# A change to a kernel

A Trainium2 kernel in raw Bass. Each change is traced through the code before it is run; then its result is given, and at the end why.

## The inputs

From the reference program:

~~~python
kernel_name = 'mk_gnn_resnorm_d1_gnn_r32_6c48cc'
~~~

The reference program's inputs, by name, type and shape:

~~~text
x: float32 [3125, 128]
src: int32 [100000]
dst: int32 [100000]
L0_gnn_Wq: float32 [2, 128, 128]
L0_gnn_bq: float32 [2, 128]
L0_gnn_Wk: float32 [2, 128, 128]
L0_gnn_bk: float32 [2, 128]
L0_gnn_Wv: float32 [2, 128, 128]
L0_gnn_bv: float32 [2, 128]
L0_gnn_Wo: float32 [2, 128, 128]
L0_gnn_bo: float32 [2, 128]
L0_gnn_Wpos: float32 [2, 128, 128]
L0_gnn_bpos: float32 [2, 128]
L0_gnn_Wdeg: float32 [2, 1, 128]
L0_gnn_bdeg: float32 [2, 128]
L0_gnn_ln1_g: float32 [2, 128]
L0_gnn_ln1_b: float32 [2, 128]
L0_gnn_ln2_g: float32 [2, 128]
L0_gnn_ln2_b: float32 [2, 128]
L0_gnn_W1: float32 [2, 128, 512]
L0_gnn_b1: float32 [2, 512]
L0_gnn_W2: float32 [2, 512, 128]
L0_gnn_b2: float32 [2, 128]
~~~

## The kernel

This version passes the check below. Parts that the changes do not touch are left out, as marked.

~~~python
import math
import numpy as np
import concourse.bass as bass
from concourse import mybir
from contextlib import ExitStack
F32 = mybir.dt.float32
BF16 = mybir.dt.bfloat16
I32 = mybir.dt.int32
ALU = mybir.AluOpType
ACT = mybir.ActivationFunctionType
AX = mybir.AxisListType
N, E, D, H, L, FF = 3125, 100000, 128, 8, 2, 512
HD = D // H
P = 128
NT = -(-N // P)
NLAST = N - (NT - 1) * P
GC = 8
GE = GC * P
WHOLE = E // GE
SECOND = GE // 2
FIRST = E - WHOLE * GE - SECOND
NG = WHOLE + 2
MW = D + H
SLOTS = 4
ROWS = 3
TURN = 2 * ROWS
UN = 5
TURN_OF_DVE = 4
NU = NT // UN
FC = FF // P
LO = 64
HI = -(-N // (2 * LO)) * 2
ER = E // P
EREST = E - P * ER
HB = 28
NHB = -(-E // (P * HB))
EC = NHB * HB
HOTS = 3
ROWS_AT = 3
FOLD_AT = 5
STATS_AT = 3
SCALES_AT = 5
QKV_AT = 9
ZT_BY = NHB - 3
EARLY_KV = 8
EARLY_AT = NHB - EARLY_KV
TAB_PIECES = (0, 6, 12, 18, 22, NT)
FIRST_SLOT, SLOT_END = 18, 42
NSLOT = SLOT_END - FIRST_SLOT
TAIL = 1
PAD = 16
EPS = 1e-5
CLIP = 50.0
SCALE = float(HD) ** 0.5
MEAN_DEG = (E + N) / N
TOFF = 32
FAR = 1 << 20
MAXPAIRS = NG * NT
WORD_BITS = 12
WORD = 1 << WORD_BITS
assert MAXPAIRS + TOFF < WORD and MAXPAIRS * WORD < 1 << 24
assert 2 * SLOT_END % TURN == 0 and 2 * SLOT_END + 10 < NG and 2 * FIRST_SLOT % TURN_OF_DVE == 0 and 2 * SLOT_END % TURN_OF_DVE == 0 and 2 * PAD >= NSLOT and NT % UN == 0 and 0 < FIRST <= SECOND and HB % 2 == 0 and ER < EC and NG % SLOTS == 3
def gnn_program(nc, x_d, src_d, dst_d, W, out_d):
    ctx = ExitStack()
    with ctx:
        def sb(name, shape, dt=F32):
            return ctx.enter_context(nc.sbuf_tensor(name, shape, dt))
        def sem(name):
            return ctx.enter_context(nc.semaphore(name))
        def spread(ap, axis, n):
            new = ap.unsqueeze(axis)
            shape = list(new.shape)
            shape[axis] = n
            return new.broadcast_to(shape)
        def sems(name, n=L):
            return [sem(f"{name}{i}") for i in range(n)]
        x = sb("x", [P, NT, D])
        qkv = sb("qkv", [P, NT, 3 * D])
# ... lines 79 to 87 left out
        hotT = sb("hotT", [P, 2, GE], BF16)
# ... lines 89 to 144 left out
        def row_buf(k, dt=F32):
            return kv_flat[0:NG, k * GE:(k + 1) * GE].bitcast(dt) if dt != F32 else kv_flat[0:NG, k * GE:(k + 1) * GE]
# ... lines 147 to 157 left out
        def carve(at, *shape):
            names = " ".join(f"d{k}" for k in range(len(shape)))
            sizes = {f"d{k}": n for k, n in enumerate(shape)}
            return qf[:, at:at + math.prod(shape)].rearrange(f"p ({names}) -> p {names}", **sizes)
        hot_lo = [carve(i * LO * HB, HB, LO) for i in range(HOTS)]
        hot_hi = [carve(HOTS * LO * HB + i * HI * HB, HB, HI) for i in range(HOTS)]
        lo_ref = sb("lo_ref", [P, LO // 2, 2], BF16)[:, :, :]
        count_bufs = [kv_flat[:, 3 * GE + i * EC:3 * GE + (i + 1) * EC] for i in range(3)]
        lo_i, hi_i = (buf.bitcast(I32) for buf in count_bufs[0:2])
        src_lo = count_bufs[2].bitcast(BF16).rearrange("p (c two) -> p c two", two=2)
        src_hi = hotT[:, :, :].rearrange("p b e -> p (b e)")[:, 0:2 * EC].rearrange("p (c two) -> p c two", two=2)
        src_ci = prod[:, 0:EC].bitcast(I32)
        zT_all = acc[:, :, 0:D]
        self_dots, self_ok, self_clip, self_scores = (
            msg[:, 0, :, :].rearrange("p c n -> p (c n)")[:, k * NT * H:(k + 1) * NT * H] for k in range(4))
        hid_slot = sb("hid_slot", [P, FF])
        ag, agT, x2, x3, z1T, z2, z2T = ([one[:, :]] for one in one_of_each.values())
        z1 = [z[:, 0, :]]
        x2_of = [x2[0], x2_odd[:, :]]
        hid = [hid_slot[:, :]]
        ps = ctx.enter_context(nc.psum_tensor("ps", [P, 8, 512], F32))
        qd = ps[:, 0:2, :].rearrange("p b n -> p (b n)")
        agg = ps[:, 2, 0:MW]
        lanes = ps[:, 3, 0:P]
        shares = ps[:, 7, 0:GC * H].rearrange("p (c h) -> p c h", h=H)
        cnt = ps[:, 4, 0:2 * HI]
        tp_first = [ps[:, u, 0:P] for u in range(2)]
        kv_banks = (2, 3, 5, 6, 0, 1)
        kv_first = ([ps[:, kv_banks[t // 2], t % 2 * 2 * D:(t % 2 + 1) * 2 * D] for t in range(EARLY_KV)] +
                    [ps[:, kv_banks[(t - EARLY_KV + 4) % 6], 0:2 * D] for t in range(EARLY_KV, NT)])
        def bank(b, n):
            return ps[:, b, 0:n]
        in_slot = {"agT": bank(5, P), "o": bank(5, P), "z1T": bank(5, P), "h": [ps[:, 6, c * P:(c + 1) * P] for c in range(FC)],
                   "y": bank(6, P), "z2T": bank(4, P), "qkv": bank(4, 3 * D)}
        in_tail = {"agT": bank(7, P), "o": bank(1, P), "z1T": bank(7, P), "h": [bank(2 + c, P) for c in range(FC)],
                   "y": bank(0, P), "z2T": bank(7, P), "kv": bank(3, 2 * D), "q": bank(6, D)}
        q_first = [ps[:, t // 4 % 4, t % 4 * D:(t % 4 + 1) * D] for t in range(NT)]
        kv_tab = [nc.dram_tensor(f"kv_tab{l}", [NT * P, 2 * D], F32) for l in range(L)]
        out_tab = nc.dram_tensor("out_tab", [NT * P, D], F32)
        pad_clear = sem("pad_clear")
        rows_clear = sem("rows_clear")
        refs_done = sem("refs_done")
        consts = sem("consts")
        src_in = sem("src_in")
        edges_in = sem("edges_in")
        x_clear = sem("x_clear")
        x_in = sem("x_in")
        raw_in = sems("raw_in")
        kept_in = sems("kept_in")
        chain = sem("chain")
        src_rows = sem("src_rows")
        rows_T = sem("rows_T")
        cols_read = sem("cols_read")
        hot_ready = sem("hot_ready")
        hot_used = sem("hot_used")
# ... lines 213 to 251 left out
        prod_done = sems("prod_done")
# ... lines 253 to 255 left out
        exp_done = sems("exp_done")
# ... lines 257 to 264 left out
        agT_ps = sems("agT_ps")
# ... lines 266 to 296 left out
        NCONST = 14
        RAW_LOADS = 16
        KEPT_LOADS = 4
        def pair_words(eng, base):
            read = {}
            def word(d):
                if d not in read:
                    w = eng.value_load(pair_tab[0:1, bass.ds(base + d + 2, 1)], min_val=0, max_val=MAXPAIRS * WORD + WORD - 1)
                    least = 0 if isinstance(base, int) and base + d < 0 else 1
                    read[d] = (eng.snap((w >> WORD_BITS).with_bounds(min_val=least, max_val=MAXPAIRS)),
                               eng.snap((w & (WORD - 1)).with_bounds(min_val=1, max_val=MAXPAIRS + TOFF)))
                return read[d]
            return word
        def tile_of(eng, pr, shift):
            return eng.snap((pr + TOFF - shift).with_bounds(min_val=0, max_val=NT - 1))
        def after(eng, semaphore, n):
            if not isinstance(n, int) or n > 0:
                eng.wait_ge(semaphore, n)
        def chunks_of(g):
            return -(-edges_of(g)[1] // P) if isinstance(g, int) else GC
        def edges_of(g):
            row = NG - 1 - g
            return ((0, FIRST), (FIRST, SECOND))[row] if row < 2 else (FIRST + SECOND + (row - 2) * GE, GE)
        def runs(slot, back):
            return slot is not None and (not isinstance(slot, int) or 0 <= slot - back < NSLOT)
        def slot_at(g):
            return g // 2 - FIRST_SLOT
        def slot_tile(eng, j):
            t = eng.value_load(slot_tab[0:1, bass.ds(j, 1)], min_val=0, max_val=NT - 1)
            return eng.snap(t.with_bounds(min_val=0, max_val=NT - 1))
        def tail_start(eng):
            t = eng.value_load(slot_tab[0:1, NSLOT:NSLOT + 1], min_val=0, max_val=NT - TAIL)
            return eng.snap(t.with_bounds(min_val=0, max_val=NT - TAIL))
        def settle(eng):
            eng.wait_ge(consts, NCONST)
        def wait_for_number(eng, semaphore, n):
            eng.wait_ge(semaphore, n)
            eng.sem_inc(numbers_read, 1)
        def slots_less_tiles(eng):
            return eng.value_load(slot_tab[0:1, NSLOT + 1:NSLOT + 2], min_val=NSLOT - NT + TAIL, max_val=NSLOT)
        def early_number(eng, done):
            return eng.snap(done + slots_less_tiles(eng))
        def early_tile(eng, done):
            return eng.snap((NT - 1 - done).with_bounds(min_val=0, max_val=NT - 1))
        def tail_number(eng):
            return eng.snap(slots_less_tiles(eng) + (NT - TAIL))
        def at(t):
            return bass.ds(t, 1)
        def transposed_by(k):
            return 0 if k <= QKV_AT else min(NT, -(-NT * (k - QKV_AT) // (ZT_BY - QKV_AT)))
# ... lines 347 to 360 left out
                def load(to, what, done=raw_in):
                    sp.dma_start(to, what).then_inc(done[l], 16)
# ... lines 363 to 383 left out
                def store(t, s):
                    if l < L - 1:
                        to = kv_tab[l + 1][t * P:(t + 1) * P, :] if isinstance(t, int) else kv_tab[l + 1][bass.ds(t * P, P), :]
                        sp.dma_start(to, qkv[:, at(t), D:3 * D].rearrange("p o d -> p (o d)")).then_inc(row_out[l], 16)
                    else:
                        to = out_d[t * P:(t + 1) * P, :] if isinstance(t, int) else out_tab[bass.ds(t * P, P), :]
                        sp.dma_start(to, z2[s]).then_inc(row_out[l], 16)
                def stored(n):
                    if not isinstance(n, int) or n > 0:
                        wait_for_number(sp, row_out[l], 16 * n)
                def ready(n):
                    wait_for_number(sp, next_done if l < L - 1 else z2_done[l], n)
# ... lines 396 to 426 left out
        def _(pool):
# ... lines 428 to 454 left out
            for l in range(L):
# ... lines 456 to 461 left out
                for g in range(NG):
# ... lines 463 to 467 left out
                    for c in range(chunks_of(g)):
                        pool.indirect_dma_start(kv[:, u, c, :], None, kv_tab[l][:, :],
                                                bass.IndirectOffsetOnAxis(ap=src_idx[:, c, at(g)], axis=0)).then_inc(kv_in[l][u], 16)
        @block.scalar
        def _(act):
            links = [0]
            def link(ins):
                links[0] += 1
                ins.then_inc(act_chain, 1)
                act.wait_ge(act_chain, links[0])
            def stats_sd():
                act.wait_ge(mv_done, 3)
                nc.scalar.activation(sd[:, :], var[:, :], ACT.Sqrt, bias=eps_col[:, :]).then_inc(sd_done, 1)
            def normalise(t):
                after(act, tp_done, t - UN + 1)
                nc.scalar.activation(z[:, t % UN, :], x[:, t, :], ACT.Identity,
                                     bias=nmr[:, at(t)], scale=rstd[:, at(t)]).then_inc(z_done, 1)
# ... lines 485 to 497 left out
            def fold_cols(l):
                act.wait_ge(f_ps, 3 * l + 1)
                nc.scalar.activation(posT, ps[:, 5, 0:P], ACT.Copy).then_inc(f_act, 1)
                link(nc.scalar.activation(cvec[:, 0:1], ps[:, 5, P:P + 1], ACT.Identity, bias=vecs[:, l, 4:5]))
                link(nc.scalar.activation(cvec[:, 1:2], cvec[:, 0:1], ACT.Identity, bias=vecs[:, l, 5:6]))
                nc.scalar.activation(c_bc, shared[:, :], ACT.Copy, scale=cvec[:, 1:2])
                nc.scalar.activation(wd_bc, ones[:, :], ACT.Copy, scale=vecs[:, l, 6:7]).then_inc(f_act, 1)
            def fold_scaled(l):
                act.wait_ge(f_ps, 3 * l + 2)
                nc.scalar.activation(w_scaled, ps[:, 6, 0:3 * D], ACT.Copy, scale=vecs[:, l, 0:1]).then_inc(f_act, 1)
            def fold_kept(l):
                act.wait_ge(f_ps, 3 * l + 3)
                nc.scalar.activation(wfold[:, l, :], ps[:, 7, 0:3 * D], ACT.Copy)
                nc.scalar.activation(degw[:, l, :], ps[:, 5, 0:3 * D], ACT.Copy)
                nc.scalar.activation(b1f[:, l, :], ps[:, 6, 0:FC], ACT.Copy)
                nc.scalar.activation(w1g[:, l, :], w1, ACT.Copy, scale=vecs[:, l, 2:3]).then_inc(f_done, 1)
# ... lines 514 to 526 left out
            for l in range(L):
                def copy_agT(n, s, banks):
                    act.wait_ge(agT_ps[l], n + 1)
                    nc.scalar.activation(agT[s], banks["agT"], ACT.Copy).then_inc(agT_done[l], 1)
                def inverse_root(n, s, which, moments, log, scale):
                    act.wait_ge(moments, n + 1)
                    nc.scalar.activation(spot[:, s, which, 8:9], spot[:, s, which, 7:8], ACT.Ln, bias=eps_col[:, :]).then_inc(log, 1)
                    act.wait_ge(log, n + 1)
                    nc.scalar.activation(spot[:, s, which, 9:10], spot[:, s, which, 8:9], ACT.Exp, scale=-0.5).then_inc(scale, 1)
                def scale_x2(n, s):
                    inverse_root(n, s, 0, x2_moments[l], x2_log[l], x2_scale[l])
                def scale_x3(n, s):
                    inverse_root(n, s, 1, x3_moments[l], x3_log[l], x3_scale[l])
                def copy_z1T(n, s, banks):
                    act.wait_ge(z1T_ps[l], n + 1)
                    nc.scalar.activation(z1T[s], banks["z1T"], ACT.Copy).then_inc(z1T_done[l], 1)
                def gelu(n, s, banks):
                    act.wait_ge(h_ps[l], n + 1)
                    for c in range(FC):
                        last = nc.scalar.activation(hid[s][:, c * P:(c + 1) * P], banks["h"][c], ACT.Gelu, bias=b1f[:, l, c:c + 1])
                    last.then_inc(h_done[l], 1)
                def copy_z2T(n, s, banks):
                    if l < L - 1:
                        act.wait_ge(z2T_ps, n + 1)
                        nc.scalar.activation(z2T[s], banks["z2T"], ACT.Identity, bias=1.0).then_inc(z2T_done, 1)
                def gelu_only():
                    nc.scalar.preload_act_table_set("gelu_and_others")
                def log_and_exp():
                    nc.scalar.preload_act_table_set("natural_log_exp_and_others")
# ... lines 556 to 558 left out
                for i in range(NU):
                    tb = slice(UN * i, UN * i + UN)
                    if l == 0:
                        act.wait_ge(qkv_done, UN * i + UN)
                    nc.scalar.activation(q_parts[:, tb, 0:D], qkv[:, tb, 0:D], ACT.Copy).then_inc(q_part[0], 1)
                for i in range(NU):
                    tb = slice(UN * i, UN * i + UN)
# ... lines 566 to 573 left out
                def one_hots(word, d, r, n):
                    a = word(d - 1)[0]
                    b, shift = word(d)
                    act.wait_ge(rows_in[l][r], 16 * (n + 1))
                    with act.Fori(a, b) as pr:
                        t = tile_of(act, pr, shift)
                        act.wait_ge(hotT_ready[l], pr + 1)
                        nc.scalar.activation(dist[:, :], dst_rows[:, r, :], ACT.Abs, bias=neg_node[:, at(t)]).then_inc(dist_done[l], 1)
                        act.wait_ge(dist_done[l], pr + 1)
                        act.wait_ge(hotT_used[l], pr + 1)
                        nc.scalar.activation(hotT[:, bass.ds(pr % 2, 1), :], dist[:, :], ACT.Relu, bias=1.0, scale=-1.0).then_inc(hotT_ready[l], 1)
                def weights(u, g):
                    act.wait_ge(att_done[l], g + 1)
                    nch = chunks_of(g)
                    scores = att[:, 0:nch * H].rearrange("p (c h) -> p c h", h=H)
                    nc.scalar.activation(msg[:, u % 2, 0:nch, D:MW], scores, ACT.Exp, scale=1.0 / SCALE)
                    nc.scalar.activation(shares[:, 0:nch, :], scores, ACT.Exp, scale=1.0 / SCALE).then_inc(exp_done[l], 1)
                act.wait_ge(self_att, l + 1)
                nc.scalar.activation(acc[:, :, D:MW], self_scores.rearrange("p (t h) -> p t h", h=H), ACT.Exp,
                                     scale=1.0 / SCALE).then_inc(self_exp, 1)
                word = pair_words(act, 0)
                one_hots(word, 0, 0, 0)
                if l == 0:
                    fold_kept(1)
                one_hots(word, 1, 1, 0)
                def edge_group(word, d, g, u, r, n, slot=None):
                    even, odd = (slot is not None and u % 2 == k for k in (0, 1))
                    if even and runs(slot, 1):
                        copy_z1T(slot - 1, 0, in_slot)
                    if even and runs(slot, 2):
                        scale_x3(slot - 2, 0)
                    weights(u, g)
                    if odd and runs(slot, 0):
                        scale_x2(slot, 0)
                    if even and runs(slot, 1):
                        gelu_only()
                        gelu(slot - 1, 0, in_slot)
                    if even and runs(slot, 2):
                        copy_z2T(slot - 2, 0, in_slot)
                    if even and runs(slot, 0):
                        copy_agT(slot, 0, in_slot)
                    if even and runs(slot, 1):
                        log_and_exp()
                    if not isinstance(g, int) or g + 2 < NG:
                        one_hots(word, d + 2, r, n)
                for g in range(TURN):
                    edge_group(word, g, g, g, (g + 2) % ROWS, (g + 2) // ROWS)
                with act.Fori(1, 2 * FIRST_SLOT // TURN) as i:
                    word = pair_words(act, TURN * i)
                    for u in range(TURN):
                        edge_group(word, u, TURN * i + u, u, (u + 2) % ROWS, TURN // ROWS * i + (u + 2) // ROWS)
                word = pair_words(act, 0)
                for g in range(2 * FIRST_SLOT, 2 * FIRST_SLOT + TURN):
                    edge_group(word, g, g, g, (g + 2) % ROWS, (g + 2) // ROWS, slot=slot_at(g))
                with act.Fori(2 * FIRST_SLOT // TURN + 1, 2 * SLOT_END // TURN) as i:
                    word = pair_words(act, TURN * i)
                    number = act.snap((TURN // 2 * i - FIRST_SLOT).with_bounds(min_val=TURN // 2, max_val=NSLOT - TURN // 2))
                    for u in range(TURN):
                        edge_group(word, u, TURN * i + u, u, (u + 2) % ROWS, TURN // ROWS * i + (u + 2) // ROWS, slot=number + u // 2)
                word = pair_words(act, 0)
# ... lines 634 to 658 left out
        def _(dve):
            links = [0]
            def link(ins):
                links[0] += 1
                ins.then_inc(chain, 1)
                dve.wait_ge(chain, links[0])
            def tile_stats(t):
                nc.vector.bn_stats(stats[:, at(t), :], x[:, at(t), :]).then_inc(st_done, 1)
            def variance():
                dve.wait_ge(st_done, NT)
                nc.vector.tensor_tensor(half_gap[:, :], stats[:, :, 1], stats[:, :, 4], ALU.subtract)
                nc.vector.tensor_tensor(mean2[:, :], stats[:, :, 1], stats[:, :, 4], ALU.add)
                nc.vector.tensor_tensor(sq_dev[:, :], stats[:, :, 2], stats[:, :, 5], ALU.add).then_inc(mv_done, 1)
                dve.wait_ge(mv_done, 1)
                nc.vector.scalar_tensor_tensor(out=gap2[:, :], in0=half_gap[:, :], scalar=0.25, in1=half_gap[:, :],
                                               op0=ALU.mult, op1=ALU.mult).then_inc(mv_done, 1)
                dve.wait_ge(mv_done, 2)
                nc.vector.scalar_tensor_tensor(out=var[:, :], in0=sq_dev[:, :], scalar=1.0 / D, in1=gap2[:, :],
                                               op0=ALU.mult, op1=ALU.add).then_inc(mv_done, 1)
            def scales():
                dve.wait_ge(sd_done, 1)
                nc.vector.reciprocal(rstd[:, :], sd[:, :]).then_inc(rstd_done, 1)
                dve.wait_ge(rstd_done, 1)
                link(nc.vector.scalar_tensor_tensor(out=nmr[:, :], in0=mean2[:, :], scalar=-0.5, in1=rstd[:, :],
                                                    op0=ALU.mult, op1=ALU.mult))
                nc.vector.tensor_scalar(nmr[:, :], nmr[:, :], 1.0, None, ALU.add).then_inc(nmr_done, 1)
# ... lines 685 to 696 left out
            def hot_block(k):
                dve.wait_ge(hot_used, k + 1)
                for hots, parts, n in ((hot_lo, src_lo, LO), (hot_hi, src_hi, HI)):
                    last = nc.vector.tensor_tensor(hots[k % HOTS].rearrange("p c (n two) -> p c n two", two=2),
                                                   spread(lo_ref[:, 0:n // 2, :], 1, HB),
                                                   spread(parts[:, k * HB:(k + 1) * HB, :], 2, n // 2), ALU.is_equal)
                last.then_inc(hot_ready, 1)
            def tile_counts():
                dve.wait_ge(src_rows, 2)
                nc.vector.tensor_reduce(ext[:, 0:1], dst_f, AX.X, ALU.min).then_inc(ext_ready, 1)
                dve.wait_ge(dst_away, 1)
                link(nc.vector.tensor_reduce(ext[:, 1:2], dst_back, AX.X, ALU.min))
                dve.wait_ge(ext_ready, 1)
                link(nc.vector.tensor_scalar(ext[:, 1:2], ext[:, 1:2], -1.0, float(N - 1), ALU.mult, ALU.add))
                link(nc.vector.tensor_copy(ext_i[:, :], ext[:, :]))
                link(nc.vector.tensor_single_scalar(ext_t[:, :], ext_i[:, :], 7, ALU.arith_shift_right))
                link(nc.vector.tensor_copy(tiles[:, :], ext_t[:, :]))
                nc.vector.scalar_tensor_tensor(out=npair[:, :], in0=tiles[:, 1:2], scalar=1.0, in1=tiles[:, 0:1],
                                               op0=ALU.add, op1=ALU.subtract).then_inc(npair_ready, 1)
# ... lines 716 to 741 left out
            def pair_words_out():
                dve.wait_ge(pair_ps, 1)
                first_ps, count_ps, tile_ps = (ps[0:1, 7, 128 * k:128 * k + NG] for k in (1, 2, 3))
                link(nc.vector.memset(pair_f[:, 2, :], float(TOFF)))
                link(nc.vector.tensor_copy(pair_f[:, 0, 2:], first_ps))
                link(nc.vector.tensor_tensor(pair_f[:, 1, 2:], pair_f[:, 0, 2:], count_ps, ALU.add))
                link(nc.vector.scalar_tensor_tensor(out=pair_f[:, 0, 2:], in0=pair_f[:, 0, 2:], scalar=float(TOFF), in1=tile_ps,
                                                    op0=ALU.add, op1=ALU.subtract))
                link(nc.vector.scalar_tensor_tensor(out=pair_f[:, 2, 2:], in0=pair_f[:, 1, 2:], scalar=float(WORD), in1=pair_f[:, 0, 2:],
                                                    op0=ALU.mult, op1=ALU.add))
                link(nc.vector.tensor_copy(pair_tab[:, :], pair_f[:, 2, :]))
                slot_words_out()
# ... lines 754 to 778 left out
            for t in range(NT):
                dve.wait_ge(qkv_ps, t + 1)
                nc.vector.scalar_tensor_tensor(out=qkv[:, t, D:3 * D], in0=degw[:, 0, D:3 * D], scalar=degn[:, t:t + 1],
                                               in1=kv_first[t], op0=ALU.mult, op1=ALU.add).then_inc(kv_done, 1)
            tile_counts()
            for t in range(NT):
                dve.wait_ge(q_ps, t // 4 + 1)
                nc.vector.scalar_tensor_tensor(out=qkv[:, t, 0:D], in0=degw[:, 0, 0:D], scalar=degn[:, t:t + 1],
                                               in1=q_first[t], op0=ALU.mult, op1=ALU.add).then_inc(qkv_done, 1)
                if t == UN:
                    pair_words_out()
            dve.wait_ge(tab_ready, 1)
            for l in range(L):
                def blocks():
                    return dve.Fori(0, NU)
                def rest(tb):
                    return acc[:, tb, 0:D]
                with blocks() as i:
# ... lines 797 to 800 left out
                    nc.vector.tensor_tensor(prod[:, 0:UN * D].rearrange("p (t d) -> p t d", d=D), qkv[:, tb, 0:D],
                                            qkv[:, tb, D:2 * D], ALU.mult).then_inc(self_prod, 1)
                    dve.wait_ge(q_part[0], l * NU + i + 1)
                    nc.vector.tensor_tensor(rest(tb), qkv[:, tb, 0:D], q_parts[:, tb, 0:D], ALU.subtract).then_inc(q_rest, 1)
                    dve.wait_ge(self_prod, l * NU + i + 1)
                    nc.vector.tensor_reduce(self_dots[:, bass.ds(UN * H * i, UN * H)],
# ... lines 807 to 810 left out
                dve.wait_ge(self_mask, l + 1)
                nc.vector.tensor_tensor(self_scores, self_clip, self_ok, ALU.mult).then_inc(self_att, 1)
                with blocks() as i:
                    tb = bass.ds(UN * i, UN)
# ... lines 815 to 818 left out
                with blocks() as i:
                    tb = bass.ds(UN * i, UN)
                    nc.vector.tensor_tensor(acc[:, tb, 0:D].rearrange("p t (h d) -> p t h d", d=HD),
                                            qkv[:, tb, 2 * D:3 * D].rearrange("p t (h d) -> p t h d", d=HD),
                                            spread(acc[:, tb, D:MW], 3, HD), ALU.mult).then_inc(self_msg, 1)
                dve.wait_ge(self_msg, l * NU + NU)
                dve.wait_ge(f_done, L)
                link(nc.vector.tensor_copy(lanes, lane_row[:, :]))
                dve.sem_inc(evac_done[l], 2)
                def evacuate(end, shift):
                    t = tile_of(dve, end - 1, shift)
                    dve.wait_ge(agg_done[l], end)
                    dve.wait_ge(evac_done[l], end + 1)
                    nc.vector.tensor_tensor(acc[:, at(t), :], acc[:, at(t), :],
                                            agg.unsqueeze(1), ALU.add).then_inc(evac_done[l], 1)
                def one_hot(u, g, t, done):
                    nch = chunks_of(g)
                    nc.vector.scalar_tensor_tensor(out=hot[:, u % 2, 0:nch, :], in0=dst_col[:, 0:nch, at(g)].broadcast_to([P, nch, P]),
                                                   scalar=neg_base[:, at(t)], in1=spread(lanes, 1, nch),
                                                   op0=ALU.add, op1=ALU.is_equal).then_inc(done[l], 1)
                def further_tiles(u, g, a, b, shift):
                    with dve.If(b > a + 1):
                        with dve.Fori(a + 1, b) as pr:
                            dve.wait_ge(agg_done[l], pr)
                            one_hot(u, g, tile_of(dve, pr, shift), hot_more)
                            evacuate(pr, shift)
                x_in_l = x if l == 0 else x1
                def share_out(t, n, s):
                    nc.vector.reciprocal(rsum[:, s, :], acc[:, at(t), D:MW].rearrange("p o h -> p (o h)")).then_inc(rs_done[l], 1)
                    dve.wait_ge(rs_done[l], n + 1)
                    nc.vector.tensor_tensor(ag[s].rearrange("p (h d) -> p h d", d=HD),
                                            acc[:, at(t), 0:D].rearrange("p o (h d) -> p (o h) d", d=HD),
                                            spread(rsum[:, s, :], 2, HD), ALU.mult).then_inc(ag_done[l], 1)
                def moments(n, s, which, source, summed, stats_done, moments_done):
                    settle(dve)
                    dve.wait_ge(summed, n + 1)
                    nc.vector.bn_stats(spot[:, s, which, 0:6], source).then_inc(stats_done, 1)
                    settle(dve)
                    dve.wait_ge(stats_done, n + 1)
                    nc.vector.bn_aggr(spot[:, s, which, 6:8], spot[:, s, which, 0:6]).then_inc(moments_done, 1)
                def add_attention(t, n, s, banks, x2s):
                    dve.wait_ge(o_ps[l], n + 1)
                    nc.vector.tensor_tensor(x2s.unsqueeze(1), x_in_l[:, at(t), :], banks["o"].unsqueeze(1), ALU.add).then_inc(x2_sum[l], 1)
                    moments(n, s, 0, x2s, x2_sum[l], x2_stats[l], x2_moments[l])
                def normalise_x2(n, s, x2s):
                    dve.wait_ge(x2_scale[l], n + 1)
                    nc.vector.tensor_scalar(z1[s], x2s, spot[:, s, 0, 6:7], spot[:, s, 0, 9:10],
                                            ALU.subtract, ALU.mult).then_inc(z1_done[l], 1)
                def add_ffn(t, n, s, banks, x2s):
                    dve.wait_ge(y_ps[l], n + 1)
                    if l < L - 1:
                        nc.vector.tensor_tensor(x1[:, at(t), :], x2s.unsqueeze(1), banks["y"].unsqueeze(1), ALU.add).then_inc(x3_sum[l], 1)
                        moments(n, s, 1, x1[:, at(t), :].rearrange("p o d -> p (o d)"), x3_sum[l], x3_stats[l], x3_moments[l])
                    else:
                        nc.vector.tensor_tensor(x3[s], x2s, banks["y"], ALU.add).then_inc(x3_sum[l], 1)
                        dve.wait_ge(x3_sum[l], n + 1)
                        nc.vector.tensor_tensor(x3[s].unsqueeze(1), x3[s].unsqueeze(1), x[:, at(t), :], ALU.add).then_inc(x3_first, 1)
                        moments(n, s, 1, x3[s], x3_first, x3_stats[l], x3_moments[l])
                def normalise_x3(t, n, s, before=None):
                    dve.wait_ge(x3_scale[l], n + 1)
                    if l < L - 1:
                        source = x1[:, at(t), :]
                    else:
                        source = x3[s].unsqueeze(1)
                        before = n if before is None else before
                        if not isinstance(before, int) or before > 0:
                            dve.wait_ge(row_out[l], 16 * before)
                    nc.vector.tensor_scalar(z2[s].unsqueeze(1), source, spot[:, s, 1, 6:7], spot[:, s, 1, 9:10],
                                            ALU.subtract, ALU.mult).then_inc(z2_done[l], 1)
                def next_row(t, n, s, banks, before=None):
                    if l < L - 1:
                        dve.wait_ge(next_ps, n + 1)
                        before = n if before is None else before
                        if not isinstance(before, int) or before > 0:
                            dve.wait_ge(row_out[l], 16 * before)
                        nc.vector.scalar_tensor_tensor(out=qkv[:, at(t), :], in0=degw[:, l + 1, :].unsqueeze(1), scalar=degn[:, at(t)],
                                                       in1=banks["qkv"].unsqueeze(1), op0=ALU.mult, op1=ALU.add).then_inc(next_done, 1)
                def edge_group(u, i, g, word, d, ahead=True, slot=None):
                    half = msg[:, u % 2, :, :]
                    b, shift = word(d)
                    even, odd = (slot is not None and u % 2 == k for k in (0, 1))
                    nch = chunks_of(g)
                    full, scores = nch * P, nch * H
                    a, last_shift = word(d - 1)
                    one_hot(u, g, tile_of(dve, a, shift), hot_done)
                    dve.wait_ge(kv_in[l][u], 16 * (GC * i + nch))
                    dve.wait_ge(hotT_used[l], b + 2)
                    nc.vector.tensor_tensor(prod[:, 0:full].rearrange("p (c d) -> p c d", d=D), kv[:, u, 0:nch, 0:D],
                                            qd[:, 0:full].rearrange("p (c d) -> p c d", d=D), ALU.mult).then_inc(prod_done[l], 1)
                    if runs(slot, 0):
                        current = slot_tile(dve, slot)
                    if odd and runs(slot, 1):
                        passed = slot_tile(dve, slot - 1)
                    if runs(slot, 2):
                        finished = slot_tile(dve, slot - 2)
                    this, other = (x2_of[(u // 2 + k) % 2] for k in (0, 1))
                    dve.wait_ge(prod_done[l], g + 1)
                    nc.vector.tensor_reduce(dots[:, 0:scores], prod[:, 0:full].rearrange("p (n d) -> p n d", d=HD), AX.X, ALU.add).then_inc(dot_done[l], 1)
                    dve.wait_ge(dot_done[l], g + 1)
                    nc.vector.tensor_tensor(not_nan[:, 0:scores], dots[:, 0:scores], dots[:, 0:scores], ALU.is_equal).then_inc(hot_more[l], 1)
                    nc.vector.tensor_scalar(clipped[:, 0:scores], dots[:, 0:scores], CLIP * SCALE, -CLIP * SCALE, ALU.min, ALU.max).then_inc(mask_done[l], 1)
                    dve.wait_ge(mask_done[l], g + 1)
                    nc.vector.tensor_tensor(att[:, 0:scores], clipped[:, 0:scores], not_nan[:, 0:scores], ALU.mult).then_inc(att_done[l], 1)
                    if even and runs(slot, 2):
                        normalise_x3(finished, slot - 2, 0)
                    if odd and runs(slot, 0):
                        add_attention(current, slot, 0, in_slot, this)
                    if odd and runs(slot, 2):
                        next_row(finished, slot - 2, 0, in_slot)
                    opened = isinstance(g, int) and g == 0
                    if not opened:
                        further_tiles(u + 1, g - 1, word(d - 2)[0], a, last_shift)
                    if even and runs(slot, 0):
                        dve.wait_ge(evac_done[l], a + 1)
                        share_out(current, slot, 0)
                    if ahead:
                        word(d + 1)
                    dve.wait_ge(exp_done[l], g + 1)
                    nc.vector.tensor_tensor(half[:, 0:nch, 0:D].rearrange("p c (h d) -> p c h d", d=HD),
                                            kv[:, u, 0:nch, D:2 * D].rearrange("p c (h d) -> p c h d", d=HD),
                                            spread(shares[:, 0:nch, :], 3, HD), ALU.mult).then_inc(msg_done[l], 1)
                    if even and runs(slot, 0):
                        dve.wait_ge(ag_done[l], slot + 1)
                    if not opened:
                        evacuate(a, last_shift)
                    if odd and runs(slot, 1):
                        add_ffn(passed, slot - 1, 0, in_slot, other)
                    if odd and runs(slot, 0):
                        normalise_x2(slot, 0, this)
                word = pair_words(dve, 0)
                for g in range(SLOTS):
                    edge_group(g, 0, g, word, g)
                with dve.Fori(1, 2 * FIRST_SLOT // SLOTS) as i:
                    word = pair_words(dve, SLOTS * i)
                    for u in range(SLOTS):
                        edge_group(u, i, SLOTS * i + u, word, u, ahead=u < SLOTS - 1)
                word = pair_words(dve, 0)
                for g in range(2 * FIRST_SLOT, 2 * FIRST_SLOT + TURN_OF_DVE):
                    edge_group(g % SLOTS, g // SLOTS, g, word, g, slot=slot_at(g))
# ... lines 958 to 996 left out
                if l < L - 1:
                    for ready, banked, done, a, b in ((1, in_tail["kv"], next_done, D, 3 * D),
# ... lines 999 to 1002 left out
                        nc.vector.scalar_tensor_tensor(out=qkv[:, 0, a:b], in0=degw[:, l + 1, a:b], scalar=degn[:, 0:1],
                                                       in1=banked, op0=ALU.mult, op1=ALU.add).then_inc(done, 1)
                if l < L - 1:
                    dve.wait_ge(next_done, n + TAIL)
# ... lines 1007 to 1009 left out
        def _(pe):
            MM = nc.tensor.matmul
# ... lines 1012 to 1014 left out
            def count(k):
                pe.wait_ge(hot_ready, k + 1)
                for c in range(0, HB, 2):
                    last = MM(cnt, hot_lo[k % HOTS][:, c:c + 2, :], hot_hi[k % HOTS][:, c:c + 2, :], start=False, stop=True, skip_group_check=True)
                last.then_inc(hot_used, 1)
            def row_transposes():
                pe.wait_ge(src_rows, 2)
                pe.wait_ge(consts, NCONST)
                for which, bank in ((src_f, 0), (dst_f, 2)):
                    for c in range(GC):
                        last = MM(ps[:, bank + c // 4, (c % 4) * NG:(c % 4 + 1) * NG], which[:, c * P:(c + 1) * P], mirror[:, :], start=True, stop=True)
                    last.then_inc(rows_T, 1)
            def pair_sums():
                pe.wait_ge(consts, NCONST)
                pe.wait_ge(npair_ready, 1)
                MM(ps[0:1, 7, 128:128 + NG], npair[:, :], opened_before[:, :], start=True, stop=True)
                MM(ps[0:1, 7, 256:256 + NG], npair[:, :], mirror[:, :], start=True, stop=True)
                MM(ps[0:1, 7, 384:384 + NG], tiles[:, 0:1], mirror[:, :], start=True, stop=True)
                MM(ps[0:1, 7, 0:NG], tiles[:, 1:2], mirror[:, :], start=True, stop=True).then_inc(pair_ps, 1)
            def fold_transpose(l):
                pe.wait_ge(raw_in[l], 16 * RAW_LOADS)
                pe.wait_ge(consts, NCONST)
                after(pe, f_done, l)
                for out, what in ((ps[:, 5, 0:P], ident[:, :]), (ps[:, 5, P:P + 1], vecs[:, l, 1:2])):
                    MM(out, wpos, what, start=True, stop=False)
                    last = MM(out, ident[:, :], what, start=False, stop=True)
                last.then_inc(f_ps, 1)
            def fold_weights(l):
                pe.wait_ge(f_act, 3 * l + 1)
                MM(ps[:, 6, 0:3 * D], posT, wqkv, start=True, stop=True).then_inc(f_ps, 1)
            def fold_centre(l):
                pe.wait_ge(f_act, 3 * l + 2)
                pe.wait_ge(f_act, 3 * l + 3)
                MM(ps[:, 7, 0:3 * D], centre[:, :], w_scaled, start=True, stop=False)
                MM(ps[:, 7, 0:3 * D], c_bc, wqkv, start=False, stop=False)
            def fold_degree(l):
                MM(ps[:, 7, 0:3 * D], shared[0:1, :], bqkv_row, start=False, stop=True)
                MM(ps[:, 5, 0:3 * D], wd_bc, wqkv, start=True, stop=True)
            def fold_hidden(l):
                for c in range(FC):
                    MM(ps[:, 6, c:c + 1], w1[:, c * P:(c + 1) * P], vecs[:, l, 3:4], start=True, stop=False)
                    last = MM(ps[:, 6, c:c + 1], b1_row[:, c * P:(c + 1) * P], ones[0:1, 0:1], start=False, stop=True)
                last.then_inc(f_ps, 1)
            def first_transpose(t):
                pe.wait_ge(cols_read, 2)
                pe.wait_ge(z_done, t + 1)
                after(pe, zT_done, t - 1)
                nc.tensor.transpose(tp_first[t % 2], z[:, t % UN, :], ident[:, :]).then_inc(tp_done, 1)
            def project_kv(t):
                pe.wait_ge(zT_done, t + 1)
                MM(kv_first[t], zT_all[:, t, :], wfold[:, 0, D:3 * D], start=True, stop=True).then_inc(qkv_ps, 1)
# ... lines 1066 to 1086 left out
            for t in range(NT):
# ... lines 1088 to 1092 left out
                if t % 4 == 3 or t == NT - 1:
                    last.then_inc(q_ps, 1)
            pe.wait_ge(qkv_done, NT)
            for part in (fold_transpose, fold_weights, fold_centre, fold_degree, fold_hidden):
                part(1)
            for l in range(L):
                pe.wait_ge(kept_in[l], 16 * KEPT_LOADS)
                def spare_products(n, b):
                    for _ in range(n):
                        MM(bank(b, 3 * D), zeros[:, :], q_parts[:, 0, :], start=True, stop=True)
                def transpose_ag(n, s, banks):
                    pe.wait_ge(ag_done[l], n + 1)
                    nc.tensor.transpose(banks["agT"], ag[s], ident[:, :]).then_inc(agT_ps[l], 1)
                def project_out(n, s, banks):
                    pe.wait_ge(agT_done[l], n + 1)
                    MM(banks["o"], agT[s], wo[:, l, :], start=True, stop=False)
                    MM(banks["o"], ones[0:1, :], bo_row[:, l, :], start=False, stop=True).then_inc(o_ps[l], 1)
                def transpose_z1(n, s, banks):
                    pe.wait_ge(z1_done[l], n + 1)
                    nc.tensor.transpose(banks["z1T"], z1[s], ident[:, :]).then_inc(z1T_ps[l], 1)
                def hidden(n, s, banks):
                    pe.wait_ge(z1T_done[l], n + 1)
                    for c in range(FC):
                        last = MM(banks["h"][c], w1g[:, l, c * P:(c + 1) * P], z1T[s], start=True, stop=True)
                    last.then_inc(h_ps[l], 1)
                def project_ffn(n, s, banks):
                    pe.wait_ge(h_done[l], n + 1)
                    for c in range(FC):
                        MM(banks["y"], hid[s][:, c * P:(c + 1) * P], w2[:, l, c, :], start=(c == 0), stop=False)
                    MM(banks["y"], ones[0:1, :], b2_row[:, l, :], start=False, stop=True).then_inc(y_ps[l], 1)
                def transpose_z2(n, s, banks):
                    if l < L - 1:
                        pe.wait_ge(z2_done[l], n + 1)
                        nc.tensor.transpose(banks["z2T"], z2[s], ident[:, :]).then_inc(z2T_ps, 1)
                def project_next(n, s, banks):
                    if l < L - 1:
                        pe.wait_ge(z2T_done, n + 1)
                        MM(banks["qkv"], z2T[s], wfold[:, l + 1, :], start=True, stop=True).then_inc(next_ps, 1)
                def gather_q(u, g, a, b, shift):
                    if not (isinstance(g, int) and g == 0):
                        pe.wait_ge(prod_done[l], g)
                    def gather_pair(pr, first):
                        t = tile_of(pe, pr, shift)
                        pe.wait_ge(hotT_ready[l], pr + 2)
                        for c in range(chunks_of(g)):
                            for k in range(3):
                                last = MM(qd[:, c * P:(c + 1) * P], hotT[:, bass.ds(pr % 2, 1), c * P:(c + 1) * P],
                                          q_parts[:, at(t), k * D:(k + 1) * D], start=first and c % 4 == 0 and k == 0,
                                          stop=True, skip_group_check=True)
                        last.then_inc(hotT_used[l], 1)
                    gather_pair(a, True)
                    with pe.If(b > a + 1):
                        with pe.Fori(a + 1, b) as pr:
                            gather_pair(pr, False)
                def sum_pair(u, g, pr, first=False):
                    if first:
                        pe.wait_ge(hot_done[l], g + 1)
                    else:
                        pe.wait_ge(hot_more[l], pr + (1 if isinstance(g, int) and g == NG - 1 else 2))
                    pe.wait_ge(evac_done[l], pr + 2)
                    nch = chunks_of(g)
                    for c in range(nch):
                        last = MM(agg, hot[:, u % 2, c, :], msg[:, u % 2, c, :], start=(c == 0), stop=(c == nch - 1))
                        if first and c == 0:
                            last.then_inc(sum_begun[l], 1)
                    last.then_inc(agg_done[l], 1)
                def sum_further(u, g, a, b):
                    with pe.If(b > a + 1):
                        with pe.Fori(a + 1, b) as pr:
                            sum_pair(u, g, pr)
                def tail_biases():
                    pe.wait_ge(prod_done[l], NG)
                    MM(in_tail["o"], ones[0:1, :], bo_row[:, l, :], start=True, stop=False)
                    MM(in_tail["y"], ones[0:1, :], b2_row[:, l, :], start=True, stop=False)
# ... lines 1167 to 1237 left out
                for c in range(FC):
                    pe.wait_ge(hid_part[l], c + 1)
                    last = MM(in_tail["y"], hid[0][:, c * P:(c + 1) * P], w2[:, l, c, :], start=False, stop=(c == FC - 1))
                last.then_inc(y_ps[l], 1)
                if l < L - 1:
                    spare_products(6, 4)
                transpose_z2(n, 0, in_tail)
                if l < L - 1:
                    pe.wait_ge(z2T_done, n + 1)
                    MM(in_tail["kv"], z2T[0], wfold[:, l + 1, D:3 * D], start=True, stop=True).then_inc(tail_ps, 1)
                    MM(in_tail["q"], z2T[0], wfold[:, l + 1, 0:D], start=True, stop=True).then_inc(tail_ps, 1)
_WEIGHTS = ["Wq", "bq", "Wk", "bk", "Wv", "bv", "Wo", "bo", "Wpos", "bpos", "Wdeg", "bdeg",
            "ln1_g", "ln1_b", "ln2_g", "ln2_b", "W1", "b1", "W2", "b2"]
def kernel(**inputs):
# ... lines 1252 to 1257 left out
    def given(name):
        a = _np.ascontiguousarray(inputs[name])
        arrays[f"in_{name}"] = a
        return nc.dram_tensor(f"in_{name}", a.shape, _mybir.dt.from_np(a.dtype), kind="ExternalInput").ap()
    x, src, dst = given("x"), given("src"), given("dst")
    weights = {k: given(f"L0_gnn_{k}") for k in _WEIGHTS}
    out = nc.dram_tensor("out_0", (N, D), _mybir.dt.float32, kind="ExternalOutput").ap()
# ... lines 1265 to 1268 left out
~~~

## The check

Each version is built for the chip and then run in the instruction-level simulator with its race detector on. The run must end, and the outputs must be finite and agree with the reference within bounds. A version can fail by a data race, a semaphore race, a deadlock, NaN or inf, wrong values, a read of memory that it has not written, or a refusal by the build. The simulator fills memory that was never written with NaN and refuses most reads of bytes that still belong to an earlier tile.

## Change 1, to the kernel above

~~~diff
--- before.py
+++ after.py
@@ -176,9 +176,9 @@
         x2_of = [x2[0], x2_odd[:, :]]
         hid = [hid_slot[:, :]]
         ps = ctx.enter_context(nc.psum_tensor("ps", [P, 8, 512], F32))
-        qd = ps[:, 0:2, :].rearrange("p b n -> p (b n)")
+        qd = [ps[:, b:b + 2, :].rearrange("p b n -> p (b n)") for b in (0, 3)]
         agg = ps[:, 2, 0:MW]
-        lanes = ps[:, 3, 0:P]
+        lanes = ps[:, 7, P:2 * P]
         shares = ps[:, 7, 0:GC * H].rearrange("p (c h) -> p c h", h=H)
         cnt = ps[:, 4, 0:2 * HI]
         tp_first = [ps[:, u, 0:P] for u in range(2)]
@@ -188,7 +188,7 @@
         def bank(b, n):
             return ps[:, b, 0:n]
         in_slot = {"agT": bank(5, P), "o": bank(5, P), "z1T": bank(5, P), "h": [ps[:, 6, c * P:(c + 1) * P] for c in range(FC)],
-                   "y": bank(6, P), "z2T": bank(4, P), "qkv": bank(4, 3 * D)}
+                   "y": bank(6, P), "z2T": ps[:, 5, P:2 * P], "qkv": ps[:, 6, P:P + 3 * D]}
         in_tail = {"agT": bank(7, P), "o": bank(1, P), "z1T": bank(7, P), "h": [bank(2 + c, P) for c in range(FC)],
                    "y": bank(0, P), "z2T": bank(7, P), "kv": bank(3, 2 * D), "q": bank(6, D)}
         q_first = [ps[:, t // 4 % 4, t % 4 * D:(t % 4 + 1) * D] for t in range(NT)]
@@ -609,6 +609,8 @@
                         gelu_only()
                         gelu(slot - 1, 0, in_slot)
                     if even and runs(slot, 2):
+                        if l < L - 1 and runs(slot, 0):
+                            act.wait_ge(agT_ps[l], slot + 1)
                         copy_z2T(slot - 2, 0, in_slot)
                     if even and runs(slot, 0):
                         copy_agT(slot, 0, in_slot)
@@ -904,7 +906,7 @@
                     dve.wait_ge(kv_in[l][u], 16 * (GC * i + nch))
                     dve.wait_ge(hotT_used[l], b + 2)
                     nc.vector.tensor_tensor(prod[:, 0:full].rearrange("p (c d) -> p c d", d=D), kv[:, u, 0:nch, 0:D],
-                                            qd[:, 0:full].rearrange("p (c d) -> p c d", d=D), ALU.mult).then_inc(prod_done[l], 1)
+                                            qd[u % 2][:, 0:full].rearrange("p (c d) -> p c d", d=D), ALU.mult).then_inc(prod_done[l], 1)
                     if runs(slot, 0):
                         current = slot_tile(dve, slot)
                     if odd and runs(slot, 1):
@@ -926,6 +928,8 @@
                     if odd and runs(slot, 2):
                         next_row(finished, slot - 2, 0, in_slot)
                     opened = isinstance(g, int) and g == 0
+                    settle(dve)
+                    dve.wait_ge(exp_done[l], g + 1)
                     if not opened:
                         further_tiles(u + 1, g - 1, word(d - 2)[0], a, last_shift)
                     if even and runs(slot, 0):
@@ -933,7 +937,6 @@
                         share_out(current, slot, 0)
                     if ahead:
                         word(d + 1)
-                    dve.wait_ge(exp_done[l], g + 1)
                     nc.vector.tensor_tensor(half[:, 0:nch, 0:D].rearrange("p c (h d) -> p c h d", d=HD),
                                             kv[:, u, 0:nch, D:2 * D].rearrange("p c (h d) -> p c h d", d=HD),
                                             spread(shares[:, 0:nch, :], 3, HD), ALU.mult).then_inc(msg_done[l], 1)
@@ -1129,14 +1132,14 @@
                         pe.wait_ge(z2T_done, n + 1)
                         MM(banks["qkv"], z2T[s], wfold[:, l + 1, :], start=True, stop=True).then_inc(next_ps, 1)
                 def gather_q(u, g, a, b, shift):
-                    if not (isinstance(g, int) and g == 0):
-                        pe.wait_ge(prod_done[l], g)
+                    if not (isinstance(g, int) and g < 2):
+                        pe.wait_ge(prod_done[l], g - 1)
                     def gather_pair(pr, first):
                         t = tile_of(pe, pr, shift)
                         pe.wait_ge(hotT_ready[l], pr + 2)
                         for c in range(chunks_of(g)):
                             for k in range(3):
-                                last = MM(qd[:, c * P:(c + 1) * P], hotT[:, bass.ds(pr % 2, 1), c * P:(c + 1) * P],
+                                last = MM(qd[u % 2][:, c * P:(c + 1) * P], hotT[:, bass.ds(pr % 2, 1), c * P:(c + 1) * P],
                                           q_parts[:, at(t), k * D:(k + 1) * D], start=first and c % 4 == 0 and k == 0,
                                           stop=True, skip_group_check=True)
                         last.then_inc(hotT_used[l], 1)
~~~

### Trace

1. The hunks, in order.
- H1: `qd` becomes two views, banks 0-1 and banks 3-4. `lanes` moves from bank 3 to `ps[:, 7, P:2 * P]`, beside `shares`.
- H2: `in_slot["z2T"]` moves from bank 4 to bank 5, columns 128-255. `in_slot["qkv"]` moves from bank 4 to bank 6, columns 128-511.
- H3: ACT waits on `agT_ps[l]` for `slot + 1` before `copy_z2T`.
- H4: the DVE product reads `qd[u % 2]`.
- H5, H6: the wait `exp_done[l] >= g + 1` moves ahead of `further_tiles`, after a new `settle(dve)`.
- H7: `gather_q` waits `prod_done[l] >= g - 1`, skips the wait for g < 2, and writes `qd[u % 2]`.

2. Shapes and sizes. Each `qd` view holds 1024 floats, equal to GE. The slice `P:P + 3 * D` ends at 512, the bank's end. WHOLE = 97, FIRST = 160, NG = 99, NT = 25, NSLOT = 24. No SBUF is added. The new operands stay PSUM views read by DVE or ACT and written by PE. `one_hot` still has one PSUM input.

3. Does `u % 2` agree between PE and DVE? On DVE, u is g % 4 or an offset in `SLOTS * i + u`, so u % 2 = g % 2. The callers of `gather_q` are left out. `sum_pair` indexes `hot[:, u % 2]` and `msg[:, u % 2]` by the group's parity, which suggests the same convention, but the argument given to `gather_q` is not printed.

4. Reuse of `qd`. The gather for g overwrites the buffer read by product g - 2, which raises `prod_done` to g - 1. For g = 2 the wait is 1, product 0. For g = 50 it is 49, product 48. For g = 98 it is 97, product 96. The read is guarded by `hotT_used[l] >= b + 2`. With `start` at c = 0 and c = 4, both banks of either view get their bits cleared. The steady state closes.

5. Group 1 now writes banks 3-4 with no `prod_done` wait. In layer 0 the earlier readers include `kv_first` (bank 3) and `q_first` (banks 0-3), read on DVE before `qkv_done` reaches NT, which PE waits for. The reader of `cnt` is not printed, but `degn` feeds those same instructions. In layer 1 the earlier users are `in_tail["h"]` (banks 2-5) and `in_tail["kv"]` (bank 3). `gather_pair` waits on `hotT_ready[1]`, which ACT raises after `act.wait_ge(self_att, l + 1)`. DVE raises `self_att` after `dve.wait_ge(next_done, n + TAIL)`, and the read of `in_tail["kv"]` increments `next_done`. The chain covers bank 3. `spare_products(6, 4)` is earlier PE work, and the Trainium skill, "TensorE: Matmul & The Clock Gate", states that matmuls finish in program order.

6. Bank 7 now has a DVE reader, `one_hot`, and an ACT writer, `weights`. The Trainium skill, "PSUM — Partial Sum Buffer", states that two engines on one bank and quadrant collide even at disjoint columns. Can `one_hot(g)` overlap `weights(g)`? It precedes the product on DVE; `dve.wait_ge(prod_done[l], g + 1)` and `att_done` follow, and ACT waits on `att_done[l] >= g + 1`. The `one_hot` in `further_tiles` during group g now follows `exp_done >= g + 1`, which is H5's purpose. `weights(g + 1)` follows `att_done >= g + 2`, raised later on DVE behind more waits. `weights(g)` is complete before `one_hot(g + 1)`. ACT against DVE closes within the groups.

7. The write of `lanes`: `link(nc.vector.tensor_copy(lanes, lane_row[:, :]))`, once per layer, after `dve.wait_ge(f_done, L)`. `fold_kept(1)` reads `ps[:, 7, 0:3 * D]` and increments `f_done` on its last instruction, so that read and PE's fold writes precede it. `pair_words_out` read bank 7 earlier on DVE under `link`. In layer 1 the copy follows the tail's `copy_z2T`, through `z2T_done`, `tail_ps` and `next_done`.

8. Does PE write bank 7 while `lanes` is still read? `in_tail["agT"]`, `["z1T"]` and `["z2T"]` are `bank(7, P)`, columns 0-127, so the data of `lanes` at 128-255 is untouched. `transpose_ag` waits on `ag_done`, raised by `share_out` of the tail tile. The last group's further tiles are drained in omitted lines; the final aggregate needs every evacuation, and the printed lines show no later `one_hot`. The bank set that the tiles handled with `early_number` use is also unprinted.

9. Bank 5 now holds `z2T` beside `agT`, `o`, `z1T`. In even group with slot s, DVE raises `z2_done` for s - 2, then `ag_done` for s. PE writes z2T(s - 2) and agT(s). H3 holds ACT's read of z2T until agT(s) is written. Against `copy_z1T(s - 1)`: ACT runs it before `weights(g)`, but `transpose_z2(s - 2)` waits only on `z2_done`. That follows `x3_scale >= s - 1`, raised by `scale_x3(s - 2)`, which ACT issues after `copy_z1T(s - 1)` and which contains `act.wait_ge(log, n + 1)`. `hidden(s - 1)` also waits on `z1T_done`. The pair is ordered. `project_out(s)` waits on `agT_done`, raised by `copy_agT` after `copy_z2T`. `add_attention(s)` reads `o` in the odd group after that matmul. The next z2T write needs `z2_done`, later on DVE.

10. Can H3 deadlock? `agT_ps >= s + 1` needs `share_out(s)`, which follows `exp_done >= g + 1` (already raised by `weights`) and `evac_done >= a + 1`, fed by earlier groups. PE's path to `transpose_ag(s)` is left out. A `project_next(s - 2)` placed before it would block on `z2T_done`. DVE consumes `next_ps` only in the odd group, after `o_ps`, which does not require that placement. For s = 24 and 25 `runs(slot, 0)` is false for integer slots and the wait is absent; inside the `Fori`, slots 3 to 23 always run.

11. Bank 6 now holds `qkv` over `h[1..3]` and beside `y`. `project_next(s - 2)` waits on `z2T_done`, raised by `copy_z2T` after `gelu(s - 1)`, so the overwrite of `h` is ordered. `next_row(s - 2)` then reads columns 128-511 on DVE in the odd group, behind `next_ps`. `project_ffn(s - 1)` writes `y` in bank 6 under `pe.wait_ge(h_done[l], n + 1)` alone, with nothing on `next_done`. If PE issues `project_ffn(s - 1)` before `project_next(s - 2)`, `next_ps` covers it. If after, `next_ps` does not cover it. That order is left out.

12. The reverse pairs in bank 6. If `y` is written first, the `qkv` write must precede `add_ffn(s - 1)`: DVE runs `next_row` first, waiting on `next_ps`. `hidden(s)` waits on `z1T_done`, downstream of `normalise_x2(s)`, which follows both reads on DVE. The `start=True` of `project_next` clears bank bits; `project_ffn` is one uninterrupted group, so no sum is broken. All closed.

13. Moved wait. `further_tiles` and `share_out` now sit behind `exp_done`, which depends on `att_done`, `z1T_ps` and `x3_moments`, all from earlier DVE work. No cycle appears.

14. Weighing. No printed line gives a certain fault. The possible ones rank as a bank 6 conflict between `next_row` and `project_ffn`, then a cycle at H3, both resting on pe_group. The riskiest new access that can be traced is `lanes` in bank 7 against `weights`, closed by the moved `dve.wait_ge(exp_done[l], g + 1)`. The forecast is a pass, with a bank race the main alternative.

Verdict before the run: it passes the check (chance of passing: 60 in 100).

### Result

The version passed the check.

## Why change 1 passed

A near version failed with a data race:

~~~text
PsumBankConflict: PSUM bank conflict (core 0): DVE READ(ps) and the earlier Activation WRITE(ps) both use PSUM bank 7, partitions 0-31, and nothing orders them: the earlier instruction is Activation instruction #104 and engine DVE is only synchronized with Activation instructions through #98.
Prior Instruction I-7059 : ACT Activation out=[dt.float32@ps_set+3584:[[4096, 128], [1, 64]]] in=[dt.float32@att_set:[[64, 128], [1, 64]], 0, 0.25, 0] func=ActivationFunctionType.Exp  update:S[exp_done0]++1
[cut]
~~~

From that version to this one:

~~~diff
--- before.py
+++ after.py
@@ -929,4 +929,6 @@
                         next_row(finished, slot - 2, 0, in_slot)
                     opened = isinstance(g, int) and g == 0
+                    settle(dve)
+                    dve.wait_ge(exp_done[l], g + 1)
                     if not opened:
                         further_tiles(u + 1, g - 1, word(d - 2)[0], a, last_shift)
@@ -936,5 +938,4 @@
                     if ahead:
                         word(d + 1)
-                    dve.wait_ge(exp_done[l], g + 1)
                     nc.vector.tensor_tensor(half[:, 0:nch, 0:D].rearrange("p c (h d) -> p c h d", d=HD),
                                             kv[:, u, 0:nch, D:2 * D].rearrange("p c (h d) -> p c h d", d=HD),
~~~

The change moves `lanes` to `ps[:, 7, P:2 * P]`, into bank 7 beside `shares`. `one_hot` on DVE reads `lanes`; `weights` on ACT writes `shares`. The deciding rule is in the Trainium skill, "PSUM — Partial Sum Buffer": two engines on one bank and quadrant collide even at disjoint columns. The message applies the same rule.

The weakest place is the `one_hot` inside `further_tiles`. DVE raises `att_done` for group g, which releases `weights(g)`, and then reaches `further_tiles`. In the near version `dve.wait_ge(exp_done[l], g + 1)` stood after that call, so nothing ordered the two. The message names the writer: I-7059, an Exp with scale 0.25, which is 1 / SCALE, writing 64 floats at offset 3584 = 7 × 512, and raising `exp_done0`. That is the `shares` write. The DVE reader is cut from the message; it is likely that `one_hot`, the only bank 7 read between the two positions of the wait.

This version places the wait ahead of `further_tiles`, so the read follows the write's completion. The first `one_hot` of group g stands ahead of `weights(g)`, which waits on `att_done[l] >= g + 1`, raised later on DVE, and behind `weights(g - 1)` through the previous group's `exp_done` wait. In the original kernel `lanes` lay in bank 3, away from `shares`. Behaviour on the chip: not run.

The trace in hindsight. The forecast was right. Step 6 decided it: it found the bank 7 pair and the moved `exp_done` wait that closes it. One sentence of step 2 is false for `lanes`: it says that the new operands are written by PE, while DVE writes `lanes`, as step 7 quotes. Step 13's list is short: ACT issues `one_hots` for group g + 1 before `weights(g)`, so `exp_done` also stands behind `act.wait_ge(hotT_used[l], pr + 1)`, which PE feeds; that no cycle follows there rests on left-out lines and on the run. The result settles, for the simulator only, the doubts left open in steps 3, 10 and 11: the parity passed to `gather_q`, a cycle at the new `agT_ps` wait, and `next_row` against `project_ffn` in bank 6. Steps 3, 8, 10 and 11 rested on left-out lines, mostly pe_group, as did step 5 for the reader of `cnt` and step 7 for the tail's call of `copy_z2T`. The bank 6 conflict ranked first in step 14 did not occur in the passing version.

To carry over. When a PSUM view moves into a bank that another engine reads or writes, list every reader and writer of the view, those inside conditional helpers such as `further_tiles` included, and check that each is ordered against the other engine's accesses, as here behind the writer's semaphore or ahead of what releases it. Disjoint columns of one bank do not separate two engines.
